# A change to a kernel

A Trainium2 kernel in Tile for eight cores. Each change is traced through the code before it is run; then its result is given, and at the end why.

## The inputs

From the reference program:

~~~python
kernel_name = 'mk_flamingo_gated_d1_seqx_r4_15021d'
~~~

The reference program's inputs, by name, type and shape, before any split over the cores:

~~~text
x: bfloat16 [4, 512, 512]
ctx_2048: bfloat16 [4, 512, 512]
g_xattn: bfloat16 [1]
g_ffn: bfloat16 [1]
L0_ffn_gamma: bfloat16 [512]
L0_ffn_beta: bfloat16 [512]
L0_ffn_mu: bfloat16 [512, 16, 128]
L0_ffn_scale: bfloat16 [1]
L0_ffn_W1: bfloat16 [16, 512, 128]
L0_ffn_b1: bfloat16 [16, 128]
L0_ffn_W2: bfloat16 [16, 128, 512]
L0_ffn_b2: bfloat16 [16, 512]
~~~

## The kernel

This version passes the check below.

~~~python
import concourse.tile as tile
from concourse import mybir
from concourse.libnrt import (
    PhysicalAddress,
    get_dma_mask_from_physical,
    logical_to_physical_core_id,
)
from concourse.masks import make_identity
BF = mybir.dt.bfloat16
F32 = mybir.dt.float32
ALU = mybir.AluOpType
ACT = mybir.ActivationFunctionType
AX = mybir.AxisListType
ENG = mybir.EngineType
MESH = ("core_a", "core_b")
EPS = 1e-5
MAGIC_FLOOR = 24576.0
def input_shard_spec():
    return {
        "x": (MESH, "hbm", None),
        "ctx_2048": (MESH, None, None),
        "L0_ffn_mu": (None, "hbm", None),
        "L0_ffn_W1": ("hbm", None, None),
        "L0_ffn_b1": ("hbm", None),
        "L0_ffn_W2": ("hbm", None, None),
        "L0_ffn_b2": ("hbm", None),
    }
def route(arm, rank):
    chip = arm.logical - arm.logical % 8
    phys = logical_to_physical_core_id(chip + rank, arm.node_id_4)
    pa = PhysicalAddress.from_phys(phys)
    mask = get_dma_mask_from_physical(arm.pa.phys, phys)
    return dict(pid=pa.pnc, routing_id=pa.rid, dma_engine_mask=mask)
def kernel(tc: tile.TileContext, ins: dict, outs: list) -> None:
    nc = tc.nc
    x_d, ctx_d = ins["x"], ins["ctx_2048"]
    mu_d = ins["L0_ffn_mu"]
    out = outs[0]
    V, S, G, T = nc.vector, nc.scalar, nc.gpsimd, nc.tensor
    with (
        tc.sbuf_pool(name="const", bufs=1) as cp,
        tc.sbuf_pool(name="wk", bufs=1) as wp,
        tc.psum_pool(name="ps", bufs=6) as pp,
        tc.psum_pool(name="pt", bufs=2) as ptp,
    ):
        xs_own = cp.tile([128, 2, 2, 512], BF, name="xs_own")
        xs_peer = cp.tile([128, 2, 2, 512], BF, name="xs_peer")
        snd = cp.tile([128, 1032], BF, name="snd")
        rcv = cp.tile([128, 1032], BF, name="rcv")
        yout = cp.tile([128, 2, 512], BF, name="yout")
        gat = cp.tile([128, 8, 1024], BF, name="gat")
        ctx_sb = wp.tile([128, 4, 512], BF, name="ctx_sb")
        x_sb = wp.tile([128, 2, 512], BF, name="x_sb")
        nc.sync.dma_start(out=ctx_sb[:], in_=ctx_d[0].rearrange("(nb p) k -> p nb k", p=128))
        nc.sync.dma_start(out=x_sb[:], in_=x_d[0].rearrange("(p t) d -> p t d", t=2))
        sc3 = cp.tile([128, 3], BF, name="sc3")
        for i, k in enumerate(("g_xattn", "g_ffn", "L0_ffn_scale")):
            G.dma_start(out=sc3[:, i : i + 1], in_=ins[k][:].partition_broadcast(128))
        gam = cp.tile([128, 512], BF, name="gam")
        bet = cp.tile([128, 512], BF, name="bet")
        G.dma_start(out=gam[:], in_=ins["L0_ffn_gamma"][:].partition_broadcast(128))
        G.dma_start(out=bet[:], in_=ins["L0_ffn_beta"][:].partition_broadcast(128))
        mu = cp.tile([128, 4, 1024], BF, name="mu")
        nc.sync.dma_start(out=mu[:], in_=mu_d[:].rearrange("(c p) e s -> p c (e s)", p=128))
        b1 = cp.tile([1, 1024], BF, name="b1")
        b2 = cp.tile([8, 512], BF, name="b2")
        nc.sync.dma_start(out=b1[:], in_=ins["L0_ffn_b1"][:].rearrange("(o e) h -> o (e h)", o=1))
        nc.sync.dma_start(out=b2[:], in_=ins["L0_ffn_b2"][:])
        W1 = cp.tile([128, 8, 4, 128], BF, name="W1")
        for e in range(8):
            nc.sync.dma_start(out=W1[:, e], in_=ins["L0_ffn_W1"][e].rearrange("(c p) h -> p c h", p=128))
        W2 = cp.tile([128, 8, 512], BF, name="W2")
        nc.sync.dma_start(out=W2[:], in_=ins["L0_ffn_W2"][:].rearrange("e p d -> p e d"))
        ident = cp.tile([128, 128], BF, name="ident")
        make_identity(nc, ident[:])
        ones = cp.tile([128, 128], BF, name="ones")
        G.memset(ones[:], 1.0)
        ind = cp.tile([128, 8, 8], BF, name="ind")
        G.memset(ind[:], 0.0)
        for e in range(8):
            G.memset(ind[:, e, e : e + 1], 1.0)
        nhalf = cp.tile([128, 8], F32, name="nhalf")
        G.memset(nhalf[:], -0.5)
        def rsqrt(o, i):
            G.tensor_tensor(o, i, nhalf[:, 0 : i.shape[-1]], ALU.pow)
        th = cp.tile([128, 2], F32, name="th")
        S.activation(th[:], sc3[:, 0:2], ACT.Tanh)
        with tc.collective(
            replica_groups=[list(range(8))],
            shared_outs=[xs_peer[:], rcv[:], gat[:]],
            sems=3,
        ) as cc:
            amw = wp.tile([128, 16], BF, name="amw")
            V.tensor_reduce(amw[:], ctx_sb[:].rearrange("p a (b k) -> p (a b) k", k=128), AX.X, ALU.max, apply_absolute_value=True)
            pa = ptp.tile([16, 128], BF, name="pa", tag="pt")
            T.transpose(pa[:], amw[:], ident[:])
            amc = wp.tile([16, 1], BF, name="amc")
            V.tensor_reduce(amc[:], pa[:], AX.X, ALU.max)
            pb = pp.tile([128, 16], F32, name="pb", tag="ps")
            T.matmul(pb[:], amc[:].to_broadcast([16, 128]), ident[0:16, 0:16], start=True, stop=True)
            safw = wp.tile([128, 16], F32, name="safw")
            V.tensor_scalar(safw[:], pb[:], 1e-6, None, ALU.max)
            scw = wp.tile([128, 16], F32, name="scw")
            V.reciprocal(scw[:], safw[:])
            V.tensor_scalar(scw[:], scw[:], 448.0, None, ALU.mult)
            dqw = wp.tile([128, 16], F32, name="dqw")
            V.tensor_scalar(dqw[:], safw[:], 1.0 / 448.0, None, ALU.mult)
            qw = wp.tile([128, 4, 512], F32, name="qw")
            pw = wp.tile([128, 4, 512], F32, name="pw")
            ww = wp.tile([128, 4, 512], F32, name="ww")
            rw = wp.tile([128, 4, 512], BF, name="rw")
            for nb in range(4):
                for kb in range(4):
                    i = nb * 4 + kb
                    S.activation(qw[:, nb, kb * 128 : (kb + 1) * 128], ctx_sb[:, nb, kb * 128 : (kb + 1) * 128], ACT.Copy, scale=scw[:, i : i + 1])
                S.activation(pw[:, nb], qw[:, nb], ACT.Abs, scale=1048576.0)
                G.tensor_scalar(pw[:, nb], pw[:, nb], MAGIC_FLOOR, None, ALU.max)
                G.tensor_tensor(ww[:, nb], pw[:, nb], qw[:, nb], ALU.add)
                G.tensor_tensor(rw[:, nb], pw[:, nb], ww[:, nb], ALU.subtract)
            wT = wp.tile([128, 4, 512], BF, name="wT")
            for kb in range(4):
                pt = ptp.tile([128, 512], BF, name="ptw", tag="pt")
                for nb in range(4):
                    T.transpose(pt[:, nb * 128 : (nb + 1) * 128], rw[:, nb, kb * 128 : (kb + 1) * 128], ident[:])
                V.tensor_tensor(
                    wT[:, kb].rearrange("p (a b) -> p a b", b=128),
                    pt[:].rearrange("p (a b) -> p a b", b=128),
                    dqw[:].rearrange("p (a b) -> p b a", b=4)[:, kb].unsqueeze(2).to_broadcast([128, 4, 128]),
                    ALU.mult,
                )
            st = wp.tile([128, 2, 6], F32, name="st")
            mv = wp.tile([128, 2, 2], F32, name="mv")
            for t in range(2):
                V.bn_stats(st[:, t], x_sb[:, t])
                V.bn_aggr(mv[:, t], st[:, t])
            rs = wp.tile([128, 2], F32, name="rs")
            V.tensor_scalar(rs[:], mv[:, :, 1], EPS, None, ALU.add)
            rsqrt(rs[:], rs[:])
            xc = wp.tile([128, 2, 512], F32, name="xc")
            for t in range(2):
                V.tensor_scalar(xc[:, t], x_sb[:, t], mv[:, t, 0:1], None, ALU.subtract)
            am = wp.tile([128, 8], F32, name="am")
            V.tensor_reduce(am[:], xc[:].rearrange("p a (b k) -> p (a b) k", k=128), AX.X, ALU.max, apply_absolute_value=True)
            saf = wp.tile([128, 8], F32, name="saf")
            scx = wp.tile([128, 8], F32, name="scx")
            dqx = wp.tile([128, 8], F32, name="dqx")
            for t in range(2):
                V.tensor_scalar(saf[:, t * 4 : t * 4 + 4], am[:, t * 4 : t * 4 + 4], rs[:, t : t + 1], 1e-4, ALU.mult, ALU.max)
            V.reciprocal(scx[:], saf[:])
            for t in range(2):
                V.tensor_scalar(scx[:, t * 4 : t * 4 + 4], scx[:, t * 4 : t * 4 + 4], rs[:, t : t + 1], 448.0, ALU.mult, ALU.mult)
            V.tensor_scalar(dqx[:], saf[:], 1.0 / 448.0, None, ALU.mult)
            qx = wp.tile([128, 8, 128], F32, name="qx")
            V.tensor_tensor(qx[:], xc[:].rearrange("p a (b k) -> p (a b) k", k=128), scx[:].unsqueeze(2).to_broadcast([128, 8, 128]), ALU.mult)
            px = wp.tile([128, 8, 128], F32, name="px")
            S.activation(px[:], qx[:], ACT.Abs, scale=1048576.0)
            wx = wp.tile([128, 8, 128], F32, name="wx")
            V.scalar_tensor_tensor(wx[:], px[:], MAGIC_FLOOR, qx[:], ALU.max, ALU.add)
            rx = wp.tile([128, 8, 128], BF, name="rx")
            V.scalar_tensor_tensor(rx[:], px[:], MAGIC_FLOOR, wx[:], ALU.max, ALU.subtract)
            xT = wp.tile([128, 4, 256], BF, name="xT")
            for i in range(8):
                V.tensor_scalar(rx[:, i], rx[:, i], dqx[:, i : i + 1], None, ALU.mult)
            for t in range(2):
                pt = ptp.tile([128, 4, 128], BF, name="ptx", tag="pt")
                for kb in range(4):
                    T.transpose(pt[:, kb], rx[:, t * 4 + kb], ident[:])
                S.activation(xT[:, :, t * 128 : (t + 1) * 128], pt[:], ACT.Copy)
            x1 = cp.tile([128, 2, 512], F32, name="x1")
            st2 = wp.tile([128, 2, 6], F32, name="st2")
            mv2 = wp.tile([128, 2, 2], F32, name="mv2")
            r2 = wp.tile([128, 2], F32, name="r2")
            ssq = wp.tile([128, 2], F32, name="ssq")
            rn = wp.tile([128, 2], F32, name="rn")
            junk = wp.tile([128, 512], F32, name="junk")
            for t in range(2):
                pm = pp.tile([128, 512], F32, name="pm", tag="ps")
                for kb in range(4):
                    T.matmul(pm[:], xT[:, kb, t * 128 : (t + 1) * 128], wT[:, kb], start=kb == 0, stop=kb == 3)
                V.scalar_tensor_tensor(x1[:, t], pm[:], th[:, 0:1], x_sb[:, t], ALU.mult, ALU.add)
                V.bn_stats(st2[:, t], x1[:, t])
                V.bn_aggr(mv2[:, t], st2[:, t])
                V.tensor_scalar(r2[:, t : t + 1], mv2[:, t, 1:2], 1.0 + EPS, EPS * EPS, ALU.mult, ALU.add)
                rsqrt(r2[:, t : t + 1], r2[:, t : t + 1])
                xl = xs_own[:, t, 0]
                xn = xs_own[:, t, 1]
                V.tensor_scalar(xl, x1[:, t], mv2[:, t, 0:1], r2[:, t : t + 1], ALU.subtract, ALU.mult)
                V.tensor_tensor(xl, xl, gam[:], ALU.mult)
                V.tensor_tensor(xl, xl, bet[:], ALU.add)
                S.activation(junk[:], xl, ACT.Square, accum_out=ssq[:, t : t + 1])
                V.tensor_scalar(rn[:, t : t + 1], ssq[:, t : t + 1], 1e-24, None, ALU.max)
                rsqrt(rn[:, t : t + 1], rn[:, t : t + 1])
                V.tensor_scalar(rn[:, t : t + 1], rn[:, t : t + 1], sc3[:, 2:3], None, ALU.mult)
                V.tensor_scalar(xn, xl, rn[:, t : t + 1], None, ALU.mult)
            for arm in tc.SwitchCoreId([ENG.Pool], n=128):
                r = arm.logical % 8
                cc.remote_dma(xs_peer[:], xs_own[:], remote_sem=cc.sems[0], **route(arm, r ^ 1))
            cc.wait_inc(cc.sems[0], 16, acquire=[xs_peer[:]])
            musq = wp.tile([128, 4, 1024], BF, name="musq")
            rmu = cp.tile([128, 8], F32, name="rmu")
            for c in range(4):
                S.activation(musq[:, c], mu[:, c], ACT.Square)
            pn = pp.tile([128, 8], F32, name="pn", tag="ps")
            for s in range(8):
                for c in range(4):
                    T.matmul(pn[:, s : s + 1], musq[:, c, s * 128 : (s + 1) * 128], ones[:, 0:1], start=c == 0, stop=c == 3)
            V.tensor_scalar(rmu[:], pn[:], 1e-24, None, ALU.max)
            rsqrt(rmu[:], rmu[:])
            xnT = cp.tile([128, 4, 512], BF, name="xnT")
            E = cp.tile([128, 8, 512], BF, name="E")
            cs = wp.tile([128, 2, 8], F32, name="cs")
            for h, xs in enumerate((xs_own, xs_peer)):
                for t in range(2):
                    nt = 2 * h + t
                    pt = ptp.tile([128, 4, 128], BF, name="ptn", tag="pt")
                    for c in range(4):
                        T.transpose(pt[:, c], xs[:, t, 1, c * 128 : (c + 1) * 128], ident[:])
                    V.tensor_copy(xnT[:, :, nt * 128 : (nt + 1) * 128], pt[:])
                for s in range(8):
                    pl = pp.tile([128, 256], F32, name="pl", tag="ps")
                    for c in range(4):
                        T.matmul(pl[:], mu[:, c, s * 128 : (s + 1) * 128], xnT[:, c, h * 256 : (h + 1) * 256], start=c == 0, stop=c == 3)
                    S.activation(E[:, s, h * 256 : (h + 1) * 256], pl[:], ACT.Exp, scale=rmu[:, s : s + 1], accum_out=cs[:, h, s : s + 1])
            rc = wp.tile([128, 8], F32, name="rc")
            diag = wp.tile([128, 8, 128], BF, name="diag")
            DA = cp.tile([128, 4, 1024], BF, name="DA")
            for s in range(8):
                V.tensor_tensor(rc[:, s : s + 1], cs[:, 0, s : s + 1], cs[:, 1, s : s + 1], ALU.add)
                V.reciprocal(rc[:, s : s + 1], rc[:, s : s + 1])
                V.tensor_scalar(diag[:, s], ident[:], rc[:, s : s + 1], None, ALU.mult)
            for hf in range(2):
                for nt in range(4):
                    pd = pp.tile([128, 4, 128], F32, name="pd", tag="ps")
                    for j in range(4):
                        s = hf * 4 + j
                        T.matmul(pd[:, j], E[:, s, nt * 128 : (nt + 1) * 128], diag[:, s], start=True, stop=True)
                    nc.any.tensor_copy(DA[:, nt, hf * 512 : (hf + 1) * 512], pd[:].rearrange("p a b -> p (a b)"))
            siT = cp.tile([128, 4, 1024], BF, name="siT")
            hT = cp.tile([128, 8, 128], BF, name="hT")
            so = cp.tile([128, 8, 512], BF, name="so")
            for hf in range(2):
                for c in range(4):
                    pi = pp.tile([128, 512], F32, name="pi", tag="ps")
                    for nt in range(4):
                        xs = (xs_own, xs_peer)[nt // 2]
                        T.matmul(pi[:], xs[:, nt % 2, 0, c * 128 : (c + 1) * 128], DA[:, nt, hf * 512 : (hf + 1) * 512], start=nt == 0, stop=nt == 3)
                    nc.any.tensor_copy(siT[:, c, hf * 512 : (hf + 1) * 512], pi[:])
                ph = pp.tile([128, 4, 128], F32, name="ph", tag="ps")
                for j in range(4):
                    e = hf * 4 + j
                    for c in range(4):
                        T.matmul(ph[:, j], W1[:, e, c], siT[:, c, e * 128 : (e + 1) * 128], start=c == 0, stop=False)
                    T.matmul(ph[:, j], b1[:, e * 128 : (e + 1) * 128], ones[0:1, 0:128], start=False, stop=True)
                S.activation(hT[:, hf * 4 : hf * 4 + 4], ph[:], ACT.Gelu)
                for j in range(4):
                    e = hf * 4 + j
                    po = pp.tile([128, 512], F32, name="po", tag="ps")
                    T.matmul(po[:], hT[:, e], W2[:, e], start=True, stop=True)
                    nc.any.tensor_copy(so[:, e], po[:])
            pr = pp.tile([8, 512], F32, name="pr", tag="ps")
            for s in range(8):
                T.matmul(pr[:], ind[:, s], E[:, s], start=s == 0, stop=s == 7)
            RT = cp.tile([8, 512], BF, name="RT")
            V.tensor_copy(RT[:], pr[:])
            pq = pp.tile([128, 4], F32, name="pq", tag="ps")
            for nt in range(4):
                T.matmul(pq[:, nt : nt + 1], RT[:, nt * 128 : (nt + 1) * 128], ones[0:8, 0:1], start=True, stop=True)
            rsum = cp.tile([128, 4], F32, name="rsum")
            V.tensor_copy(rsum[:], pq[:])
            V.tensor_copy(snd[:, 1024:1028].bitcast(F32), rsum[:, 2:4])
            V.memset(snd[:, 1028:1032], 0.0)
            def combine(nt):
                pc = pp.tile([128, 512], F32, name="pc", tag="ps")
                for s in range(8):
                    T.matmul(pc[:], E[:, s, nt * 128 : (nt + 1) * 128], so[:, s], start=s == 0, stop=False)
                T.matmul(pc[:], RT[:, nt * 128 : (nt + 1) * 128], b2[:], start=False, stop=True)
                return pc
            for t in range(2):
                pc = combine(2 + t)
                nc.any.tensor_copy(snd[:, t * 512 : (t + 1) * 512], pc[:])
            for arm in tc.SwitchCoreId([ENG.Pool], n=128):
                r = arm.logical % 8
                cc.remote_dma(rcv[:], snd[:], remote_sem=cc.sems[1], **route(arm, r ^ 1))
            cc.wait_inc(cc.sems[1], 16, acquire=[rcv[:]])
            den = wp.tile([128, 2], F32, name="den")
            V.tensor_tensor(den[:], rsum[:, 0:2], rcv[:, 1024:1028].bitcast(F32), ALU.add)
            V.reciprocal(den[:], den[:])
            V.tensor_scalar(den[:], den[:], th[:, 1:2], None, ALU.mult)
            fin = wp.tile([128, 2, 512], F32, name="fin")
            for t in range(2):
                pc = combine(t)
                V.tensor_tensor(fin[:, t], pc[:], rcv[:, t * 512 : (t + 1) * 512], ALU.add)
                V.scalar_tensor_tensor(yout[:, t], fin[:, t], den[:, t : t + 1], x1[:, t], ALU.mult, ALU.add)
            for arm in tc.SwitchCoreId([ENG.Pool, ENG.SP], n=128):
                r = arm.logical % 8
                if r:
                    cc.remote_dma(gat[:, r], yout[:].rearrange("p t d -> p (t d)"), remote_sem=cc.sems[2], **route(arm, 0))
                else:
                    cc.wait_inc(cc.sems[2], 3 * 16 + 4 * 8, acquire=[gat[:]])
                    o = out[:].rearrange("b n d -> (b n d)").rearrange("(r p f) -> p r f", r=8, p=128)
                    nc.sync.dma_start(out=o[:, 0], in_=yout[:].rearrange("p t d -> p (t d)"))
                    nc.sync.dma_start(out=o[:, 1:8], in_=gat[:, 1:8])
~~~

## The check

Each version is built for the chip and then run in the instruction-level simulator with its race detector on. The run must end, and the outputs must be finite and agree with the reference within bounds. A version can fail by a data race, a semaphore race, a deadlock, NaN or inf, wrong values, a read of memory that it has not written, or a refusal by the build. The simulator fills memory that was never written with NaN and refuses most reads of bytes that still belong to an earlier tile. Tile gives a tile its slot at its first write; tiles of one tag take their slots in the order in which the code first writes them, while other ready work may be reordered; a deadlock over slots is found when the kernel is built. The race detector takes semaphore waits and drains, with what follows from them, as order. Queue order serves between TensorE's matmuls and transposes, except in the row-tile case below; on another engine it does not order a compute instruction's write after an earlier compute instruction's read, whatever the distance. It also counts as data races, when nothing orders them, two engines on one PSUM bank and 32-partition quadrant, reads included; two matmuls from different row tiles of one tiling mode into one bank and quadrant; and two Pool instructions in which different Q7 cores both read or both write the same 16 partitions, the cores being counted from each operand's start partition. A wait on an engine's compute instruction covers its earlier compute instructions. Most reads of SBUF or PSUM bytes last written under another tensor's name are refused, padding included.

## Change 1, to the kernel above

~~~diff
--- before.py
+++ after.py
@@ -43,80 +43,130 @@
         tc.psum_pool(name="ps", bufs=6) as pp,
         tc.psum_pool(name="pt", bufs=2) as ptp,
     ):
-        xs_own = cp.tile([128, 2, 2, 512], BF, name="xs_own")
-        xs_peer = cp.tile([128, 2, 2, 512], BF, name="xs_peer")
-        snd = cp.tile([128, 1032], BF, name="snd")
-        rcv = cp.tile([128, 1032], BF, name="rcv")
-        yout = cp.tile([128, 2, 512], BF, name="yout")
-        gat = cp.tile([128, 8, 1024], BF, name="gat")
+        e1s = cp.tile([128, 1028], BF, name="e1s")
+        e1r = cp.tile([128, 1028], BF, name="e1r")
+        snd = [cp.tile([128, 516], BF, name=f"snd{t}") for t in range(2)]
+        rcv = [cp.tile([128, 516], BF, name=f"rcv{t}") for t in range(2)]
+        yout = [cp.tile([128, 512], BF, name="yout0"), cp.tile([128, 256], BF, name="yout1"), cp.tile([128, 256], BF, name="yout2")]
+        gat = [cp.tile([128, 8, 512], BF, name="gat0"), cp.tile([128, 8, 256], BF, name="gat1"), cp.tile([128, 8, 256], BF, name="gat2")]
         ctx_sb = wp.tile([128, 4, 512], BF, name="ctx_sb")
-        x_sb = wp.tile([128, 2, 512], BF, name="x_sb")
-        nc.sync.dma_start(out=ctx_sb[:], in_=ctx_d[0].rearrange("(nb p) k -> p nb k", p=128))
-        nc.sync.dma_start(out=x_sb[:], in_=x_d[0].rearrange("(p t) d -> p t d", t=2))
+        x_sb = cp.tile([128, 2, 512], BF, name="x_sb")
+        cv = ctx_d[0].rearrange("(nb p) k -> p nb k", p=128)
+        nc.sync.dma_start(out=ctx_sb[:, 0:2], in_=cv[:, 0:2])
+        nc.scalar.dma_start(out=x_sb[:], in_=x_d[0].rearrange("(p t) d -> p t d", t=2))
+        nc.sync.dma_start(out=ctx_sb[:, 2:4], in_=cv[:, 2:4])
         sc3 = cp.tile([128, 3], BF, name="sc3")
         for i, k in enumerate(("g_xattn", "g_ffn", "L0_ffn_scale")):
             G.dma_start(out=sc3[:, i : i + 1], in_=ins[k][:].partition_broadcast(128))
         gam = cp.tile([128, 512], BF, name="gam")
         bet = cp.tile([128, 512], BF, name="bet")
-        G.dma_start(out=gam[:], in_=ins["L0_ffn_gamma"][:].partition_broadcast(128))
-        G.dma_start(out=bet[:], in_=ins["L0_ffn_beta"][:].partition_broadcast(128))
+        nc.sync.dma_start(out=gam[:], in_=ins["L0_ffn_gamma"][:].partition_broadcast(128))
+        nc.sync.dma_start(out=bet[:], in_=ins["L0_ffn_beta"][:].partition_broadcast(128))
+        b1r = wp.tile([8, 128], BF, name="b1r")
+        nc.sync.dma_start(out=b1r[:], in_=ins["L0_ffn_b1"][:])
         mu = cp.tile([128, 4, 1024], BF, name="mu")
         nc.sync.dma_start(out=mu[:], in_=mu_d[:].rearrange("(c p) e s -> p c (e s)", p=128))
-        b1 = cp.tile([1, 1024], BF, name="b1")
-        b2 = cp.tile([8, 512], BF, name="b2")
-        nc.sync.dma_start(out=b1[:], in_=ins["L0_ffn_b1"][:].rearrange("(o e) h -> o (e h)", o=1))
-        nc.sync.dma_start(out=b2[:], in_=ins["L0_ffn_b2"][:])
-        W1 = cp.tile([128, 8, 4, 128], BF, name="W1")
-        for e in range(8):
-            nc.sync.dma_start(out=W1[:, e], in_=ins["L0_ffn_W1"][e].rearrange("(c p) h -> p c h", p=128))
+        W1 = cp.tile([128, 4, 8, 128], BF, name="W1")
+        for c in range(4):
+            nc.sync.dma_start(out=W1[:, c], in_=ins["L0_ffn_W1"][:, c * 128 : (c + 1) * 128].rearrange("e p h -> p e h"))
         W2 = cp.tile([128, 8, 512], BF, name="W2")
         nc.sync.dma_start(out=W2[:], in_=ins["L0_ffn_W2"][:].rearrange("e p d -> p e d"))
+        b2b = cp.tile([128, 4, 512], BF, name="b2b")
+        b2r = cp.tile([1, 4, 512], BF, name="b2r")
+        b2v = ins["L0_ffn_b2"][:].rearrange("(e two) d -> two e d", two=2)
+        nc.sync.dma_start(out=b2r[:], in_=b2v[1:2])
+        nc.sync.dma_start(out=b2b[:], in_=b2v[0].partition_broadcast(128))
         ident = cp.tile([128, 128], BF, name="ident")
         make_identity(nc, ident[:])
         ones = cp.tile([128, 128], BF, name="ones")
         G.memset(ones[:], 1.0)
-        ind = cp.tile([128, 8, 8], BF, name="ind")
-        G.memset(ind[:], 0.0)
-        for e in range(8):
-            G.memset(ind[:, e, e : e + 1], 1.0)
+        identf = cp.tile([128, 128], F32, name="identf")
+        G.tensor_copy(identf[:], ident[:])
         nhalf = cp.tile([128, 8], F32, name="nhalf")
         G.memset(nhalf[:], -0.5)
+        XW = cp.tile([128, 4, 8, 132], BF, name="XW")
+        G.memset(XW[:, :, :, 128:129], 1.0)
         def rsqrt(o, i):
             G.tensor_tensor(o, i, nhalf[:, 0 : i.shape[-1]], ALU.pow)
         th = cp.tile([128, 2], F32, name="th")
         S.activation(th[:], sc3[:, 0:2], ACT.Tanh)
         with tc.collective(
             replica_groups=[list(range(8))],
-            shared_outs=[xs_peer[:], rcv[:], gat[:]],
-            sems=3,
+            shared_outs=[e1r[:], rcv[0][:], rcv[1][:], gat[0][:], gat[1][:], gat[2][:]],
+            sems=6,
         ) as cc:
             amw = wp.tile([128, 16], BF, name="amw")
-            V.tensor_reduce(amw[:], ctx_sb[:].rearrange("p a (b k) -> p (a b) k", k=128), AX.X, ALU.max, apply_absolute_value=True)
+            for g in range(2):
+                V.tensor_reduce(amw[:, g * 8 : g * 8 + 8], ctx_sb[:, 2 * g : 2 * g + 2].rearrange("p a (b k) -> p (a b) k", k=128), AX.X, ALU.max, apply_absolute_value=True)
             pa = ptp.tile([16, 128], BF, name="pa", tag="pt")
             T.transpose(pa[:], amw[:], ident[:])
             amc = wp.tile([16, 1], BF, name="amc")
             V.tensor_reduce(amc[:], pa[:], AX.X, ALU.max)
             pb = pp.tile([128, 16], F32, name="pb", tag="ps")
             T.matmul(pb[:], amc[:].to_broadcast([16, 128]), ident[0:16, 0:16], start=True, stop=True)
+            st = wp.tile([128, 2, 6], F32, name="st")
+            mv = wp.tile([128, 2, 2], F32, name="mv")
+            for t in range(2):
+                V.bn_stats(st[:, t], x_sb[:, t])
+                V.bn_aggr(mv[:, t], st[:, t])
+            rs = wp.tile([128, 2], F32, name="rs")
+            V.tensor_scalar(rs[:], mv[:, :, 1], EPS, None, ALU.add)
+            rsqrt(rs[:], rs[:])
             safw = wp.tile([128, 16], F32, name="safw")
             V.tensor_scalar(safw[:], pb[:], 1e-6, None, ALU.max)
             scw = wp.tile([128, 16], F32, name="scw")
             V.reciprocal(scw[:], safw[:])
             V.tensor_scalar(scw[:], scw[:], 448.0, None, ALU.mult)
             dqw = wp.tile([128, 16], F32, name="dqw")
-            V.tensor_scalar(dqw[:], safw[:], 1.0 / 448.0, None, ALU.mult)
+            V.tensor_scalar(dqw[:], safw[:], th[:, 0:1], 1.0 / 448.0, ALU.mult, ALU.mult)
             qw = wp.tile([128, 4, 512], F32, name="qw")
             pw = wp.tile([128, 4, 512], F32, name="pw")
-            ww = wp.tile([128, 4, 512], F32, name="ww")
             rw = wp.tile([128, 4, 512], BF, name="rw")
-            for nb in range(4):
+            def quant_w(nb):
                 for kb in range(4):
                     i = nb * 4 + kb
                     S.activation(qw[:, nb, kb * 128 : (kb + 1) * 128], ctx_sb[:, nb, kb * 128 : (kb + 1) * 128], ACT.Copy, scale=scw[:, i : i + 1])
                 S.activation(pw[:, nb], qw[:, nb], ACT.Abs, scale=1048576.0)
-                G.tensor_scalar(pw[:, nb], pw[:, nb], MAGIC_FLOOR, None, ALU.max)
-                G.tensor_tensor(ww[:, nb], pw[:, nb], qw[:, nb], ALU.add)
-                G.tensor_tensor(rw[:, nb], pw[:, nb], ww[:, nb], ALU.subtract)
+                V.tensor_scalar(pw[:, nb], pw[:, nb], MAGIC_FLOOR, None, ALU.max)
+                V.tensor_tensor(qw[:, nb], pw[:, nb], qw[:, nb], ALU.add)
+                G.tensor_tensor(rw[:, nb], pw[:, nb], qw[:, nb], ALU.subtract)
+            xc = wp.tile([128, 2, 512], F32, name="xc")
+            for t in range(2):
+                V.tensor_scalar(xc[:, t], x_sb[:, t], mv[:, t, 0:1], None, ALU.subtract)
+            quant_w(0)
+            am = wp.tile([128, 8], F32, name="am")
+            V.tensor_reduce(am[:], xc[:].rearrange("p a (b k) -> p (a b) k", k=128), AX.X, ALU.max, apply_absolute_value=True)
+            saf = wp.tile([128, 8], F32, name="saf")
+            scx = wp.tile([128, 8], F32, name="scx")
+            dqx = wp.tile([128, 8], F32, name="dqx")
+            for t in range(2):
+                V.tensor_scalar(saf[:, t * 4 : t * 4 + 4], am[:, t * 4 : t * 4 + 4], rs[:, t : t + 1], 1e-4, ALU.mult, ALU.max)
+            V.reciprocal(scx[:], saf[:])
+            for t in range(2):
+                V.tensor_scalar(scx[:, t * 4 : t * 4 + 4], scx[:, t * 4 : t * 4 + 4], rs[:, t : t + 1], 448.0, ALU.mult, ALU.mult)
+            V.tensor_scalar(dqx[:], saf[:], 1.0 / 448.0, None, ALU.mult)
+            quant_w(1)
+            qx = wp.tile([128, 8, 128], F32, name="qx")
+            px = wp.tile([128, 8, 128], F32, name="px")
+            wx = wp.tile([128, 8, 128], F32, name="wx")
+            rx = wp.tile([128, 8, 128], BF, name="rx")
+            xT = wp.tile([128, 4, 256], BF, name="xT")
+            xcb = xc[:].rearrange("p a (b k) -> p (a b) k", k=128)
+            def quant_x(t):
+                sl = slice(t * 4, t * 4 + 4)
+                V.tensor_tensor(qx[:, sl], xcb[:, sl], scx[:, sl].unsqueeze(2).to_broadcast([128, 4, 128]), ALU.mult)
+                S.activation(px[:, sl], qx[:, sl], ACT.Abs, scale=1048576.0)
+                V.scalar_tensor_tensor(wx[:, sl], px[:, sl], MAGIC_FLOOR, qx[:, sl], ALU.max, ALU.add)
+                V.scalar_tensor_tensor(rx[:, sl], px[:, sl], MAGIC_FLOOR, wx[:, sl], ALU.max, ALU.subtract)
+                for i in range(t * 4, t * 4 + 4):
+                    V.tensor_scalar(rx[:, i], rx[:, i], dqx[:, i : i + 1], None, ALU.mult)
+                pt = ptp.tile([128, 4, 128], BF, name="ptx", tag="pt")
+                for kb in range(4):
+                    T.transpose(pt[:, kb], rx[:, t * 4 + kb], ident[:])
+                S.activation(xT[:, :, t * 128 : (t + 1) * 128], pt[:], ACT.Copy)
+            quant_w(2)
+            quant_x(0)
+            quant_w(3)
             wT = wp.tile([128, 4, 512], BF, name="wT")
             for kb in range(4):
                 pt = ptp.tile([128, 512], BF, name="ptw", tag="pt")
@@ -128,175 +178,172 @@
                     dqw[:].rearrange("p (a b) -> p b a", b=4)[:, kb].unsqueeze(2).to_broadcast([128, 4, 128]),
                     ALU.mult,
                 )
-            st = wp.tile([128, 2, 6], F32, name="st")
-            mv = wp.tile([128, 2, 2], F32, name="mv")
-            for t in range(2):
-                V.bn_stats(st[:, t], x_sb[:, t])
-                V.bn_aggr(mv[:, t], st[:, t])
-            rs = wp.tile([128, 2], F32, name="rs")
-            V.tensor_scalar(rs[:], mv[:, :, 1], EPS, None, ALU.add)
-            rsqrt(rs[:], rs[:])
-            xc = wp.tile([128, 2, 512], F32, name="xc")
-            for t in range(2):
-                V.tensor_scalar(xc[:, t], x_sb[:, t], mv[:, t, 0:1], None, ALU.subtract)
-            am = wp.tile([128, 8], F32, name="am")
-            V.tensor_reduce(am[:], xc[:].rearrange("p a (b k) -> p (a b) k", k=128), AX.X, ALU.max, apply_absolute_value=True)
-            saf = wp.tile([128, 8], F32, name="saf")
-            scx = wp.tile([128, 8], F32, name="scx")
-            dqx = wp.tile([128, 8], F32, name="dqx")
-            for t in range(2):
-                V.tensor_scalar(saf[:, t * 4 : t * 4 + 4], am[:, t * 4 : t * 4 + 4], rs[:, t : t + 1], 1e-4, ALU.mult, ALU.max)
-            V.reciprocal(scx[:], saf[:])
-            for t in range(2):
-                V.tensor_scalar(scx[:, t * 4 : t * 4 + 4], scx[:, t * 4 : t * 4 + 4], rs[:, t : t + 1], 448.0, ALU.mult, ALU.mult)
-            V.tensor_scalar(dqx[:], saf[:], 1.0 / 448.0, None, ALU.mult)
-            qx = wp.tile([128, 8, 128], F32, name="qx")
-            V.tensor_tensor(qx[:], xc[:].rearrange("p a (b k) -> p (a b) k", k=128), scx[:].unsqueeze(2).to_broadcast([128, 8, 128]), ALU.mult)
-            px = wp.tile([128, 8, 128], F32, name="px")
-            S.activation(px[:], qx[:], ACT.Abs, scale=1048576.0)
-            wx = wp.tile([128, 8, 128], F32, name="wx")
-            V.scalar_tensor_tensor(wx[:], px[:], MAGIC_FLOOR, qx[:], ALU.max, ALU.add)
-            rx = wp.tile([128, 8, 128], BF, name="rx")
-            V.scalar_tensor_tensor(rx[:], px[:], MAGIC_FLOOR, wx[:], ALU.max, ALU.subtract)
-            xT = wp.tile([128, 4, 256], BF, name="xT")
-            for i in range(8):
-                V.tensor_scalar(rx[:, i], rx[:, i], dqx[:, i : i + 1], None, ALU.mult)
-            for t in range(2):
-                pt = ptp.tile([128, 4, 128], BF, name="ptx", tag="pt")
-                for kb in range(4):
-                    T.transpose(pt[:, kb], rx[:, t * 4 + kb], ident[:])
-                S.activation(xT[:, :, t * 128 : (t + 1) * 128], pt[:], ACT.Copy)
             x1 = cp.tile([128, 2, 512], F32, name="x1")
             st2 = wp.tile([128, 2, 6], F32, name="st2")
             mv2 = wp.tile([128, 2, 2], F32, name="mv2")
             r2 = wp.tile([128, 2], F32, name="r2")
             ssq = wp.tile([128, 2], F32, name="ssq")
-            rn = wp.tile([128, 2], F32, name="rn")
-            junk = wp.tile([128, 512], F32, name="junk")
-            for t in range(2):
+            rn = cp.tile([128, 2], F32, name="rn")
+            junk = wp.tile([128, 512], BF, name="junk")
+            xg = wp.tile([128, 2, 512], F32, name="xg")
+            xl = cp.tile([128, 2, 512], BF, name="xl")
+            e1v = e1s[:, 0:1024].rearrange("p (c n) -> p c n", c=4)
+            def tile_ln(t):
                 pm = pp.tile([128, 512], F32, name="pm", tag="ps")
+                T.matmul(pm[:], ident[:], x_sb[:, t], start=True, stop=False)
                 for kb in range(4):
-                    T.matmul(pm[:], xT[:, kb, t * 128 : (t + 1) * 128], wT[:, kb], start=kb == 0, stop=kb == 3)
-                V.scalar_tensor_tensor(x1[:, t], pm[:], th[:, 0:1], x_sb[:, t], ALU.mult, ALU.add)
-                V.bn_stats(st2[:, t], x1[:, t])
+                    T.matmul(pm[:], xT[:, kb, t * 128 : (t + 1) * 128], wT[:, kb], start=False, stop=kb == 3)
+                V.bn_stats(st2[:, t], pm[:])
                 V.bn_aggr(mv2[:, t], st2[:, t])
                 V.tensor_scalar(r2[:, t : t + 1], mv2[:, t, 1:2], 1.0 + EPS, EPS * EPS, ALU.mult, ALU.add)
                 rsqrt(r2[:, t : t + 1], r2[:, t : t + 1])
-                xl = xs_own[:, t, 0]
-                xn = xs_own[:, t, 1]
-                V.tensor_scalar(xl, x1[:, t], mv2[:, t, 0:1], r2[:, t : t + 1], ALU.subtract, ALU.mult)
-                V.tensor_tensor(xl, xl, gam[:], ALU.mult)
-                V.tensor_tensor(xl, xl, bet[:], ALU.add)
-                S.activation(junk[:], xl, ACT.Square, accum_out=ssq[:, t : t + 1])
+                V.scalar_tensor_tensor(xg[:, t], pm[:], mv2[:, t, 0:1], gam[:], ALU.subtract, ALU.mult)
+                S.activation(x1[:, t], pm[:], ACT.Copy)
+                V.scalar_tensor_tensor(xl[:, t], xg[:, t], r2[:, t : t + 1], bet[:], ALU.mult, ALU.add)
+                S.activation(junk[:], xl[:, t], ACT.Square, accum_out=ssq[:, t : t + 1])
                 V.tensor_scalar(rn[:, t : t + 1], ssq[:, t : t + 1], 1e-24, None, ALU.max)
                 rsqrt(rn[:, t : t + 1], rn[:, t : t + 1])
                 V.tensor_scalar(rn[:, t : t + 1], rn[:, t : t + 1], sc3[:, 2:3], None, ALU.mult)
-                V.tensor_scalar(xn, xl, rn[:, t : t + 1], None, ALU.mult)
+                pt = ptp.tile([128, 4, 128], BF, name="ptn", tag="pt")
+                for c in range(4):
+                    T.transpose(pt[:, c], xl[:, t, c * 128 : (c + 1) * 128], ident[:])
+                S.activation(e1v[:, :, t * 128 : (t + 1) * 128], pt[:], ACT.Copy)
+            tile_ln(0)
+            quant_x(1)
+            tile_ln(1)
+            V.tensor_copy(e1s[:, 1024:1028].bitcast(F32), rn[:])
             for arm in tc.SwitchCoreId([ENG.Pool], n=128):
                 r = arm.logical % 8
-                cc.remote_dma(xs_peer[:], xs_own[:], remote_sem=cc.sems[0], **route(arm, r ^ 1))
-            cc.wait_inc(cc.sems[0], 16, acquire=[xs_peer[:]])
+                cc.remote_dma(e1r[:], e1s[:], remote_sem=cc.sems[0], **route(arm, r ^ 1))
+            cc.wait_inc(cc.sems[0], 16, acquire=[e1r[:]])
+            e1w = e1r[:, 0:1024].rearrange("p (c n) -> p c n", c=4)
+            rnp = e1r[:, 1024:1028].bitcast(F32)
             musq = wp.tile([128, 4, 1024], BF, name="musq")
-            rmu = cp.tile([128, 8], F32, name="rmu")
             for c in range(4):
                 S.activation(musq[:, c], mu[:, c], ACT.Square)
             pn = pp.tile([128, 8], F32, name="pn", tag="ps")
             for s in range(8):
                 for c in range(4):
                     T.matmul(pn[:, s : s + 1], musq[:, c, s * 128 : (s + 1) * 128], ones[:, 0:1], start=c == 0, stop=c == 3)
+            rmu = wp.tile([128, 8], F32, name="rmu")
             V.tensor_scalar(rmu[:], pn[:], 1e-24, None, ALU.max)
             rsqrt(rmu[:], rmu[:])
-            xnT = cp.tile([128, 4, 512], BF, name="xnT")
-            E = cp.tile([128, 8, 512], BF, name="E")
-            cs = wp.tile([128, 2, 8], F32, name="cs")
-            for h, xs in enumerate((xs_own, xs_peer)):
-                for t in range(2):
-                    nt = 2 * h + t
-                    pt = ptp.tile([128, 4, 128], BF, name="ptn", tag="pt")
+            rmb = wp.tile([128, 1024], F32, name="rmb")
+            for g in range(2):
+                pr = pp.tile([128, 4, 128], F32, name="pr", tag="ps")
+                for j in range(4):
+                    T.matmul(pr[:, j], rmu[:, g * 4 + j : g * 4 + j + 1].to_broadcast([128, 128]), identf[:], start=True, stop=True)
+                S.activation(rmb[:, g * 512 : (g + 1) * 512], pr[:].rearrange("p a b -> p (a b)"), ACT.Copy)
+            for c in range(4):
+                for g in range(2):
+                    sl = slice(g * 512, (g + 1) * 512)
+                    (V if c < 2 else G).tensor_tensor(mu[:, c, sl], mu[:, c, sl], rmb[:, sl], ALU.mult)
+            pb1 = ptp.tile([128, 8], BF, name="pb1", tag="pt")
+            T.transpose(pb1[:], b1r[:], ident[0:8, 0:8])
+            b1 = cp.tile([128, 8], F32, name="b1")
+            V.tensor_copy(b1[:], pb1[:])
+            EA = cp.tile([128, 4, 1024], BF, name="EA")
+            rsum2 = wp.tile([128, 4, 2], F32, name="rsum2")
+            rsum = cp.tile([128, 4], F32, name="rsum")
+            def lhs(nt, c):
+                return (e1v, e1w)[nt // 2][:, c, (nt % 2) * 128 : (nt % 2 + 1) * 128]
+            def proj(nt):
+                for g in range(2):
+                    px_ = pp.tile([128, 4, 128], F32, name="pxw", tag="ps")
                     for c in range(4):
-                        T.transpose(pt[:, c], xs[:, t, 1, c * 128 : (c + 1) * 128], ident[:])
-                    V.tensor_copy(xnT[:, :, nt * 128 : (nt + 1) * 128], pt[:])
-                for s in range(8):
-                    pl = pp.tile([128, 256], F32, name="pl", tag="ps")
+                        T.matmul(px_[:], lhs(nt, c), W1[:, c, g * 4 : g * 4 + 4], start=c == 0, stop=c == 3)
+                    nc.any.tensor_copy(XW[:, nt, g * 4 : g * 4 + 4, 0:128], px_[:])
+            def logits(nt):
+                sc = rn[:, nt : nt + 1] if nt < 2 else rnp[:, nt - 2 : nt - 1]
+                for g in range(2):
+                    pl = pp.tile([128, 512], F32, name="pl", tag="ps")
                     for c in range(4):
-                        T.matmul(pl[:], mu[:, c, s * 128 : (s + 1) * 128], xnT[:, c, h * 256 : (h + 1) * 256], start=c == 0, stop=c == 3)
-                    S.activation(E[:, s, h * 256 : (h + 1) * 256], pl[:], ACT.Exp, scale=rmu[:, s : s + 1], accum_out=cs[:, h, s : s + 1])
-            rc = wp.tile([128, 8], F32, name="rc")
-            diag = wp.tile([128, 8, 128], BF, name="diag")
-            DA = cp.tile([128, 4, 1024], BF, name="DA")
-            for s in range(8):
-                V.tensor_tensor(rc[:, s : s + 1], cs[:, 0, s : s + 1], cs[:, 1, s : s + 1], ALU.add)
-                V.reciprocal(rc[:, s : s + 1], rc[:, s : s + 1])
-                V.tensor_scalar(diag[:, s], ident[:], rc[:, s : s + 1], None, ALU.mult)
-            for hf in range(2):
+                        T.matmul(pl[:], lhs(nt, c), mu[:, c, g * 512 : (g + 1) * 512], start=c == 0, stop=c == 3)
+                    S.activation(EA[:, nt, g * 512 : (g + 1) * 512], pl[:], ACT.Exp, scale=sc, accum_out=rsum2[:, nt, g : g + 1])
+            EB = cp.tile([128, 8, 512], BF, name="EB")
+            def flip(s):
+                pt = ptp.tile([128, 512], BF, name="ptE", tag="pt")
                 for nt in range(4):
-                    pd = pp.tile([128, 4, 128], F32, name="pd", tag="ps")
-                    for j in range(4):
-                        s = hf * 4 + j
-                        T.matmul(pd[:, j], E[:, s, nt * 128 : (nt + 1) * 128], diag[:, s], start=True, stop=True)
-                    nc.any.tensor_copy(DA[:, nt, hf * 512 : (hf + 1) * 512], pd[:].rearrange("p a b -> p (a b)"))
-            siT = cp.tile([128, 4, 1024], BF, name="siT")
+                    T.transpose(pt[:, nt * 128 : (nt + 1) * 128], EA[:, nt, s * 128 : (s + 1) * 128], ident[:])
+                V.tensor_copy(EB[:, s], pt[:])
+            proj(0)
+            proj(1)
+            logits(0)
+            logits(1)
+            logits(2)
+            logits(3)
+            gd = wp.tile([128, 1], F32, name="gd")
+            S.activation(gd[:], rsum2[:, 3, 1:2], ACT.Gelu)
+            proj(2)
+            proj(3)
+            V.tensor_tensor(rsum[:], rsum2[:, :, 0], rsum2[:, :, 1], ALU.add)
+            V.tensor_copy(snd[0][:, 512:516].bitcast(F32), rsum[:, 2:4])
+            hs = wp.tile([128, 8, 128], BF, name="hs")
+            rcs = wp.tile([128, 8], F32, name="rcs")
             hT = cp.tile([128, 8, 128], BF, name="hT")
             so = cp.tile([128, 8, 512], BF, name="so")
-            for hf in range(2):
-                for c in range(4):
-                    pi = pp.tile([128, 512], F32, name="pi", tag="ps")
+            def hidden(k):
+                ph = pp.tile([128, 2, 130], F32, name="ph", tag="ps")
+                for j in range(2):
+                    e = 2 * k + j
                     for nt in range(4):
-                        xs = (xs_own, xs_peer)[nt // 2]
-                        T.matmul(pi[:], xs[:, nt % 2, 0, c * 128 : (c + 1) * 128], DA[:, nt, hf * 512 : (hf + 1) * 512], start=nt == 0, stop=nt == 3)
-                    nc.any.tensor_copy(siT[:, c, hf * 512 : (hf + 1) * 512], pi[:])
-                ph = pp.tile([128, 4, 128], F32, name="ph", tag="ps")
-                for j in range(4):
-                    e = hf * 4 + j
-                    for c in range(4):
-                        T.matmul(ph[:, j], W1[:, e, c], siT[:, c, e * 128 : (e + 1) * 128], start=c == 0, stop=False)
-                    T.matmul(ph[:, j], b1[:, e * 128 : (e + 1) * 128], ones[0:1, 0:128], start=False, stop=True)
-                S.activation(hT[:, hf * 4 : hf * 4 + 4], ph[:], ACT.Gelu)
-                for j in range(4):
-                    e = hf * 4 + j
-                    po = pp.tile([128, 512], F32, name="po", tag="ps")
+                        T.matmul(ph[:, j, 0:129], EA[:, nt, e * 128 : (e + 1) * 128], XW[:, nt, e, 0:129], start=nt == 0, stop=nt == 3)
+                V.reciprocal(rcs[:, 2 * k : 2 * k + 2], ph[:, :, 128])
+                pt = ptp.tile([128, 2, 128], BF, name="pth", tag="pt")
+                for j in range(2):
+                    e = 2 * k + j
+                    V.tensor_scalar(hs[:, e], ph[:, j, 0:128], rcs[:, e : e + 1], None, ALU.mult)
+                    T.transpose(pt[:, j], hs[:, e], ident[:])
+                    S.activation(hT[:, e], pt[:, j], ACT.Gelu, bias=b1[:, e : e + 1])
+            def slot_out(e):
+                po = pp.tile([128, 512], F32, name="po", tag="ps")
+                if e % 2 == 0:
                     T.matmul(po[:], hT[:, e], W2[:, e], start=True, stop=True)
-                    nc.any.tensor_copy(so[:, e], po[:])
-            pr = pp.tile([8, 512], F32, name="pr", tag="ps")
-            for s in range(8):
-                T.matmul(pr[:], ind[:, s], E[:, s], start=s == 0, stop=s == 7)
-            RT = cp.tile([8, 512], BF, name="RT")
-            V.tensor_copy(RT[:], pr[:])
-            pq = pp.tile([128, 4], F32, name="pq", tag="ps")
-            for nt in range(4):
-                T.matmul(pq[:, nt : nt + 1], RT[:, nt * 128 : (nt + 1) * 128], ones[0:8, 0:1], start=True, stop=True)
-            rsum = cp.tile([128, 4], F32, name="rsum")
-            V.tensor_copy(rsum[:], pq[:])
-            V.tensor_copy(snd[:, 1024:1028].bitcast(F32), rsum[:, 2:4])
-            V.memset(snd[:, 1028:1032], 0.0)
-            def combine(nt):
-                pc = pp.tile([128, 512], F32, name="pc", tag="ps")
+                    V.tensor_tensor(so[:, e], po[:], b2b[:, e // 2], ALU.add)
+                else:
+                    T.matmul(po[:], ones[0:1, 0:128], b2r[:, e // 2], start=True, stop=False)
+                    T.matmul(po[:], hT[:, e], W2[:, e], start=False, stop=True)
+                    S.activation(so[:, e], po[:], ACT.Copy)
+            for k in range(4):
+                hidden(k)
+                flip(2 * k)
+                flip(2 * k + 1)
+            for e in range(8):
+                slot_out(e)
+            def combine(nt, lo=0, hi=512):
+                pc = pp.tile([128, hi - lo], F32, name="pc", tag="ps")
                 for s in range(8):
-                    T.matmul(pc[:], E[:, s, nt * 128 : (nt + 1) * 128], so[:, s], start=s == 0, stop=False)
-                T.matmul(pc[:], RT[:, nt * 128 : (nt + 1) * 128], b2[:], start=False, stop=True)
+                    T.matmul(pc[:], EB[:, s, nt * 128 : (nt + 1) * 128], so[:, s, lo:hi], start=s == 0, stop=s == 7)
                 return pc
+            den = wp.tile([128, 2], F32, name="den")
+            z = wp.tile([128, 2, 512], F32, name="z")
             for t in range(2):
                 pc = combine(2 + t)
-                nc.any.tensor_copy(snd[:, t * 512 : (t + 1) * 512], pc[:])
-            for arm in tc.SwitchCoreId([ENG.Pool], n=128):
-                r = arm.logical % 8
-                cc.remote_dma(rcv[:], snd[:], remote_sem=cc.sems[1], **route(arm, r ^ 1))
-            cc.wait_inc(cc.sems[1], 16, acquire=[rcv[:]])
-            den = wp.tile([128, 2], F32, name="den")
-            V.tensor_tensor(den[:], rsum[:, 0:2], rcv[:, 1024:1028].bitcast(F32), ALU.add)
+                nc.any.tensor_copy(snd[t][:, 0:512], pc[:])
+                n = 516 if t == 0 else 512
+                for arm in tc.SwitchCoreId([ENG.Pool], n=128):
+                    r = arm.logical % 8
+                    cc.remote_dma(rcv[t][:, 0:n], snd[t][:, 0:n], remote_sem=cc.sems[1 + t], **route(arm, r ^ 1))
+            cc.wait_inc(cc.sems[1], 16, acquire=[rcv[0][:]])
+            V.tensor_tensor(den[:], rsum[:, 0:2], rcv[0][:, 512:516].bitcast(F32), ALU.add)
             V.reciprocal(den[:], den[:])
             V.tensor_scalar(den[:], den[:], th[:, 1:2], None, ALU.mult)
-            fin = wp.tile([128, 2, 512], F32, name="fin")
-            for t in range(2):
-                pc = combine(t)
-                V.tensor_tensor(fin[:, t], pc[:], rcv[:, t * 512 : (t + 1) * 512], ALU.add)
-                V.scalar_tensor_tensor(yout[:, t], fin[:, t], den[:, t : t + 1], x1[:, t], ALU.mult, ALU.add)
+            V.scalar_tensor_tensor(z[:, 0], rcv[0][:, 0:512], den[:, 0:1], x1[:, 0], ALU.mult, ALU.add)
+            pc = combine(0)
+            V.scalar_tensor_tensor(yout[0][:], pc[:], den[:, 0:1], z[:, 0], ALU.mult, ALU.add)
+            cc.wait_inc(cc.sems[2], 16, acquire=[rcv[1][:]])
+            V.scalar_tensor_tensor(z[:, 1], rcv[1][:, 0:512], den[:, 1:2], x1[:, 1], ALU.mult, ALU.add)
+            for i in range(2):
+                pc = combine(1, i * 256, i * 256 + 256)
+                V.scalar_tensor_tensor(yout[1 + i][:], pc[:], den[:, 1:2], z[:, 1, i * 256 : i * 256 + 256], ALU.mult, ALU.add)
+            o = out[:].rearrange("b n d -> (b n d)").rearrange("(r p t d) -> p r t d", r=8, p=128, t=2)
+            parts = [o[:, :, 0, :], o[:, :, 1, 0:256], o[:, :, 1, 256:512]]
             for arm in tc.SwitchCoreId([ENG.Pool, ENG.SP], n=128):
                 r = arm.logical % 8
-                if r:
-                    cc.remote_dma(gat[:, r], yout[:].rearrange("p t d -> p (t d)"), remote_sem=cc.sems[2], **route(arm, 0))
-                else:
-                    cc.wait_inc(cc.sems[2], 3 * 16 + 4 * 8, acquire=[gat[:]])
-                    o = out[:].rearrange("b n d -> (b n d)").rearrange("(r p f) -> p r f", r=8, p=128)
-                    nc.sync.dma_start(out=o[:, 0], in_=yout[:].rearrange("p t d -> p (t d)"))
-                    nc.sync.dma_start(out=o[:, 1:8], in_=gat[:, 1:8])
+                for i in range(3):
+                    if r:
+                        cc.remote_dma(gat[i][:, r], yout[i][:], remote_sem=cc.sems[3 + i], **route(arm, 0))
+                    else:
+                        nc.sync.dma_start(out=parts[i][:, 0], in_=yout[i][:])
+                        cc.wait_inc(cc.sems[3 + i], 3 * 16 + 4 * 8, acquire=[gat[i][:]])
+                        nc.sync.dma_start(out=parts[i][:, 1:8], in_=gat[i][:, 1:8])
~~~

### Trace

1. The hunks, in order.
 - Buffers: `xs_own`/`xs_peer` become `e1s`/`e1r`; `snd` and `rcv` split in 2; `yout` and `gat` split in 3; `x_sb` moves to `cp`.
 - Loads: ctx in two DMAs, x on the scalar queue, `W1` laid out by c, `b1r`, `b2b`, `b2r`.
 - Constants: `ind` goes; `identf` and `XW` with a ones column arrive.
 - Collective: `sems` goes from 3 to 6, with six shared outputs.
 - Quantisation: reordered, `ww` folded into `qw`, gate folded into `dqw`.
 - LayerNorm: residual enters by matmul, and the transpose happens before the exchange.
 - Router: `mu` scaled in place through `rmb`; logits become token-major `EA`.
 - Experts: `XW = x W1`, then `hidden`, `flip`, `slot_out`, `combine`.
 - Output: two exchanges and three gathers.

2. Space. `cp` in bytes: exchange, yout and gather tiles 26816; x_sb, sc3, gam, bet, mu, W1, W2 28704; b2b and b2r 8192; identities, ones, nhalf, XW, th 9536; x1, rn, xl, b1, EA, rsum, EB, hT, so about 32900. That is near 106 KB. `wp` holds ctx 4096, qw/pw/rw 20480, xc/qx/px/wx 16384, rx/xT/wT 8192, junk/xg 5120, musq 8192, rmb 4096, hs 2048, z 4096 and small tiles: near 74 KB. About 180 KB lies well under the 208 KiB usable. PSUM stays at 6 + 2 banks; the widest tiles are 512 fp32 (2048 bytes), and `ph` is 260 fp32, 1040 bytes.

3. In-place quantisation. `V.tensor_tensor(qw[:, nb], pw[:, nb], qw[:, nb], ALU.add)` overwrites `qw` after ScalarE's Abs read it. Is that write ordered after the read? Both use one tile, so a WAR dependency is traced. Output and input addresses coincide element for element. Then `rw = pw - qw` is minus the rounded value, as before, and `rx` is also negative; the product keeps its sign. `dqw` now carries `th[:, 0:1]`, an fp32 [128,1] scalar written by Tanh beforehand.

4. Residual. `T.matmul(pm[:], ident[:], x_sb[:, t], start=True, stop=False)` puts x exactly into fp32 PSUM, then four matmuls add th·attention. Five matmuls, one start, one stop. VectorE reads `pm` twice and ScalarE once (`x1` copy): might these collide on the bank? Tile serialises same-bank accesses of two engines within a tensor, so no overlap exists. Each VectorE op has only `pm` from PSUM; `gam` is SBUF. Algebra: `(x1-mean)*gam`, then `*r2 + bet`, the old LayerNorm. `junk` in bf16 is harmless: the Trainium skill has the ScalarE accumulator add fp32 results, and `ssq` is fp32.

5. First exchange. `e1v` is [128,4,256] over columns 0..1023; t=0 fills 0:128 of each c, t=1 fills 128:256. `rn` goes through columns 1024:1028 bitcast to fp32, byte 2048, aligned, two values. All 1028 columns are thus written before `cc.remote_dma(e1r[:], e1s[:], ...)`. One DMA increments `sems[0]` by 16, and the wait is 16 with `e1r` acquired. `rnp[:, nt - 2 : nt - 1]` gives columns 0 and 1 for nt=2 and 3.

6. `mu` scaling. `rmu[:, s:s+1].to_broadcast([128,128])` against `identf`, both fp32: out[m,n] = sum over k of rmu[k,s]·I[k,n] = rmu[n,s]. Column s·128+n of `rmb` matches column s·128+n of `mu`. `identf` is written by a Pool copy from `ident`, itself written earlier; both cover partitions from 0, so each Q7 core touches its own 16. The in-place `mu` multiply must follow the `musq` reads; it does, through `rmu` and tracked WAR. The GpSimd share reads and writes SBUF only.

7. `proj` and `logits`. For nt=0, g=0: out [128,4,128], four matmuls, copied to `XW[:, 0, 0:4, 0:128]`. At nt=3, g=1 slots 4..7 are filled. Column 128 comes from `G.memset(XW[:, :, :, 128:129], 1.0)`; columns 129..131 are never read because the moving slice is `0:129`. `EA` gets exp(rn·logit); `rsum2[:, nt, g]` sums 512 slots, and g=0+1 gives this core's part of the slot denominator. All eight entries are written before `rsum`. The peer's raw `xl` was sent, so `XW` is correctly unscaled by rn.

8. `hidden`. k=0: j=0 accumulates nt=0..3 into `ph[:,0,0:129]`, then j=1 starts in the same bank. Does the second start damage the first? It clears bits, not data, and group 0 has finished accumulating; this closes. Column 128 is the token sum of E, so `hs = ph/colsum` is the dispatch softmax times XW. The transpose gives [h, slot], on which `b1[:, e]` is a per-partition bias; `b1` is the [8,128] load transposed. k=3 handles e=6,7. In `pth`, ScalarE reads half 0 while PE may want half 1: one tile, one bank, serialised by Tile.

9. `slot_out`. e=0 adds `b2b[:,0]`, from `b2v[0]`, rows 0,2,4,6. e=7 uses `b2r[:,3]`, row 7. The K=1 bias matmul starts the bank over all 128 output partitions, then K=128 accumulates. Different row tiles of one tiling mode? One occupies the small row tile at row 0, the other the full array, so they are not two row tiles of one mode, and TensorE queue order serves. `b2v[0].partition_broadcast(128)` is a two-dimensional broadcast giving [128,4,512]; a source may repeat.

10. `flip` and `combine`. EB[slot, token] for s comes from four transposes. `combine` starts at s=0 and stops at s=7. `so` already holds b2, replacing RT·b2. Column halves 0:256 and 256:512 cover tile 1.

11. Slots. On `pt`, pth(k), flip(2k), flip(2k+1) rotate over two slots. Can a tile need a later one of its own tag? pth ends with Gelu, needing `ph` and `hs`; flip needs `EA` only. On `ps`, a `pm` ends with its LayerNorm reads, `pxw`, `pl`, `po` with one evacuation. No backward edge appears. `proj(0)` does not need the peer; `logits(2)` needs only the earlier exchange.

12. Second exchange. `snd[0]` has 512 data columns plus 512:516 for rsum, written first. n=516 for t=0, 512 for t=1. `rcv[1]` columns 512:516 stay unwritten and unread. Each DMA has its own semaphore, `sems[1]` and `sems[2]`, each waited to 16; both sends precede both waits on every core, so no cross-core cycle forms.

13. Gather. `sems[3..5]`, each with seven senders and one DMA each, so 3·16 + 4·8 = 80 holds per semaphore and only the full count meets the wait. `gat[i][:, 0]` is unwritten, but only `1:8` is read. `parts` are t=0, then t=1 halves; `(r p t d)` agrees with the old f = t·512 + d. Local output DMA comes from `yout[i]`, written in full.

14. Weighing. No fault was found. The riskiest access is the read of `XW[:, nt, e, 0:129]` with `ph[:, :, 128]`, closed by the ones memset of `128:129`. The less certain points are the fp32 broadcast matmul, the 2-D partition broadcast and the three waits inside one switch arm. bf16 rounding of scaled `mu`, `XW` and `hs` adds only small errors. The forecast is that the version passes.

Verdict before the run: it passes the check (chance of passing: 86 in 100).

### Result

The version produced NaN or inf.

~~~text
concourse.bass_interp.WorkerFailure: Worker process crashed during simulation: 7 (exit code 1)
Worker 7 raised bass_rust.NonfiniteError: e1s_106 has 3 nan elements, 0.002279912451361868%
~~~

## Trying a fix

The message counts 3 NaN elements in `e1s`, whose 128·1028 = 131584 bf16 elements make 3 exactly the printed 0.00228%. `V.tensor_copy(e1s[:, 1024:1028].bitcast(F32), rn[:])` sets this off: each finite fp32 leaves two bf16 words, and its low word holds arbitrary mantissa bits, which spell a bf16 NaN when bits 14 to 7 are all ones and bits 6 to 0 are not all zero. With 256 low words, about one is expected, so three are likely these. Step 5 checked only alignment. The old `rsum` summed eight bf16 values, so its low words were mostly zero; the new `rsum` sums full fp32 exponentials, and `snd[0]` has the same slip. A repair can carry both as finite bf16 words. A rounded part and a bf16 remainder fit the same four columns, keep far more accuracy than one bf16 word and use operations already present.

~~~diff
--- before.py
+++ after.py
@@ -212,5 +212,6 @@
             quant_x(1)
             tile_ln(1)
-            V.tensor_copy(e1s[:, 1024:1028].bitcast(F32), rn[:])
+            V.tensor_copy(e1s[:, 1024:1026], rn[:])
+            V.tensor_tensor(e1s[:, 1026:1028], rn[:], e1s[:, 1024:1026], ALU.subtract)
             for arm in tc.SwitchCoreId([ENG.Pool], n=128):
                 r = arm.logical % 8
@@ -218,5 +219,5 @@
             cc.wait_inc(cc.sems[0], 16, acquire=[e1r[:]])
             e1w = e1r[:, 0:1024].rearrange("p (c n) -> p c n", c=4)
-            rnp = e1r[:, 1024:1028].bitcast(F32)
+            rnp = cp.tile([128, 2], F32, name="rnp")
             musq = wp.tile([128, 4, 1024], BF, name="musq")
             for c in range(4):
@@ -271,4 +272,5 @@
             logits(0)
             logits(1)
+            V.tensor_tensor(rnp[:], e1r[:, 1024:1026], e1r[:, 1026:1028], ALU.add)
             logits(2)
             logits(3)
@@ -278,5 +280,6 @@
             proj(3)
             V.tensor_tensor(rsum[:], rsum2[:, :, 0], rsum2[:, :, 1], ALU.add)
-            V.tensor_copy(snd[0][:, 512:516].bitcast(F32), rsum[:, 2:4])
+            V.tensor_copy(snd[0][:, 512:514], rsum[:, 2:4])
+            V.tensor_tensor(snd[0][:, 514:516], rsum[:, 2:4], snd[0][:, 512:514], ALU.subtract)
             hs = wp.tile([128, 8, 128], BF, name="hs")
             rcs = wp.tile([128, 8], F32, name="rcs")
@@ -326,5 +329,6 @@
                     cc.remote_dma(rcv[t][:, 0:n], snd[t][:, 0:n], remote_sem=cc.sems[1 + t], **route(arm, r ^ 1))
             cc.wait_inc(cc.sems[1], 16, acquire=[rcv[0][:]])
-            V.tensor_tensor(den[:], rsum[:, 0:2], rcv[0][:, 512:516].bitcast(F32), ALU.add)
+            V.tensor_tensor(den[:], rcv[0][:, 512:514], rcv[0][:, 514:516], ALU.add)
+            V.tensor_tensor(den[:], den[:], rsum[:, 0:2], ALU.add)
             V.reciprocal(den[:], den[:])
             V.tensor_scalar(den[:], den[:], th[:, 1:2], None, ALU.mult)
~~~

Every word of both exchange tails is now a rounded finite value or its small remainder, so no bf16 view can show a NaN pattern. The sum restores about 16 significant bits, far finer than the bf16 operands beside it. Message sizes and semaphore counts stay the same, and `rnp` adds one tiny tile. The remaining risk is a later fault that the stop in `e1s` hid, in the router, expert or gather stages, which have not yet been seen to run. Chance of passing: 85 in 100.

The patched version passed the check.

The pass bears out the bit-pattern reading; the `snd[0]` hunk was not tested alone, nor was the patched version run on a chip. The patch quiets the check rather than curing a computing fault: the old bytes gave exact values, the new pair only about 16 significant bits of `rn` and `rsum`. The first try's "Step 5 checked only alignment" is false: it also found "All 1028 columns are thus written".

## Why change 1 failed

Rule, inferred from the message and borne out by the run: most operands that an instruction or a DMA reads are scanned for non-finite values in the dtype of the view through which they are read, whatever dtype their last writer used; a read without a bitcast takes the tile's declared dtype. The scan likely falls at `cc.remote_dma(e1r[:], e1s[:], ...)`, which covers the whole tile. Before the change the first exchange carried only true bf16 values, in `xs_own`.

On a chip nothing would be harmed, because the copy moves bytes and `rnp` reads them back as fp32; only the checker objects.

The trace in hindsight. Step 5 went wrong. It reached the line and closed it with "goes through columns 1024:1028 bitcast to fp32, byte 2048, aligned, two values". What those bits mean under `BF`, the dtype in which the send reads `e1s[:]` without a bitcast, was not asked. The declaration `e1s = cp.tile([128, 1028], BF, name="e1s")`, the send's read of `e1s[:]` without a bitcast, the full-precision `rn` and the check's demand for finite values together pointed to it.

Step 12 passed the same pattern in `snd[0]`, whose `rsum` is now a sum of fp32 accumulator outputs. The failing run is not known to have got that far, and the patched version mends both places at once. The passing kernel's own bitcast of `rsum` into `snd` made the pattern look safe, though it was so only through the values it carried.

Steps 12 and 14 also treat `cc.wait_inc` as a wait in place. As called here, it only declares a count; later accesses to the acquired buffers wait.

To carry over. When fp32 values are packed through a bitcast into a bf16 tile that is then sent through a bf16 view, read their low halves as bf16 and ask whether their bits can spell NaN or inf; sending a rounded bf16 part and its bf16 remainder avoids the false NaN at the price of some low bits.
